# A change to a kernel

A Trainium2 kernel in Tile. Each change is traced through the code before it is run; then its result is given, and at the end why.

## The inputs

From the reference program:

~~~python
kernel_name = 'mk_xattn_ffn_d2_seqx_r4_0d2c97'
~~~

The reference program's inputs, by name, type and shape:

~~~text
x: float32 [4, 512, 256]
ctx_768: float32 [4, 1601, 192]
mask_BxS_bf1: bool [4, 512]
mask_BxS2_bf1: bool [4, 1601]
L0_xattn_Wq: float32 [256, 256]
L0_xattn_bq: float32 [256]
L0_xattn_Wk: float32 [192, 256]
L0_xattn_bk: float32 [256]
L0_xattn_Wv: float32 [192, 256]
L0_xattn_bv: float32 [256]
L0_xattn_Wo: float32 [256, 256]
L0_xattn_bo: float32 [256]
L0_ffn_Wg: float32 [256, 8]
L0_ffn_W11: float32 [8, 256, 512]
L0_ffn_W12: float32 [8, 256, 512]
L0_ffn_W2: float32 [8, 512, 256]
L1_xattn_Wq: float32 [256, 128]
L1_xattn_Wk: float32 [192, 128]
L1_xattn_Wv: float32 [192, 256]
L1_xattn_W_film_in: float32 [256, 512]
L1_xattn_b_film_in: float32 [512]
L1_xattn_W_film_out: float32 [256, 512]
L1_xattn_b_film_out: float32 [512]
L1_xattn_g_norm_in: float32 [256]
L1_xattn_b_norm_in: float32 [256]
L1_xattn_g_norm_out: float32 [256]
L1_xattn_b_norm_out: float32 [256]
L1_xattn_g_ffn: float32 [256]
L1_xattn_b_ffn: float32 [256]
L1_xattn_W1: float32 [256, 1024]
L1_xattn_b1: float32 [1024]
L1_xattn_W2: float32 [1024, 256]
L1_xattn_b2: float32 [256]
L1_xattn_log_dt: float32 [256]
L1_xattn_A_re: float32 [256, 64]
L1_xattn_A_im: float32 [256, 64]
L1_xattn_C_re: float32 [256, 64]
L1_xattn_C_im: float32 [256, 64]
L1_xattn_D_skip: float32 [256]
L1_xattn_mod_gate: float32 []
L1_ffn_Wq: float32 [16, 64, 256]
L1_ffn_Wk: float32 [16, 64, 256]
L1_ffn_Wv: float32 [8, 64, 256]
L1_ffn_Ws: float32 [16, 8, 256]
L1_ffn_Wd: float32 [16, 8, 256]
L1_ffn_Wo: float32 [8, 256, 64]
~~~

## The kernel

This version passes the check below. Parts that the changes do not touch are left out, as marked.

~~~python
import math
from contextlib import ExitStack
import numpy as np
import concourse.bass as bass
import concourse.tile as tile
from concourse import mybir
from concourse.masks import make_identity
from concourse._compat import with_exitstack
F32 = mybir.dt.float32
I32 = mybir.dt.int32
U8 = mybir.dt.uint8
AF = mybir.ActivationFunctionType
ALU = mybir.AluOpType
AX = mybir.AxisListType
PSUM = bass.MemoryType.PSUM
P = 128
B, S, C = 4, 512, 256
NT = B * S // P
QT = S // P
G, CKV = 1601, 192
NG = (G + P - 1) // P
GL = G - (NG - 1) * P
NKV = [(n * 512, min(512, G - n * 512)) for n in range((G + 511) // 512)]
# ... lines 24 to 26 left out
FE, FI = 8, 512
XH, XD, TOPK = 4, 32, 32
XSCALE = 1.0 / math.sqrt(XD)
BIG = float(2.0**100)
# ... lines 31 to 55 left out
    c0 = pool.tile([P, G], F32, name="c0", tag="c0")
    nc.sync.dma_start(c0, a["ctxT"][b, 0:P, :])
    c1 = pool.tile([CKV - P + 1, G], F32, name="c1", tag="c1")
# ... lines 59 to 61 left out
def attend(nc, tc, a, xr, ident, ones, evac, normalized, flag):
    NU = 26
    LEAD = 30
    with ExitStack() as st:
        wp = st.enter_context(tc.tile_pool(name="a_w", bufs=1))
        p1 = st.enter_context(tc.tile_pool(name="a_1", bufs=1))
        p2 = st.enter_context(tc.tile_pool(name="a_2", bufs=2))
        p3 = st.enter_context(tc.tile_pool(name="a_3", bufs=3))
        ps_s = st.enter_context(tc.tile_pool(name="a_s", bufs=3, space=PSUM))
        ps_t = st.enter_context(tc.tile_pool(name="a_t", bufs=3, space=PSUM))
        ps_a = st.enter_context(tc.tile_pool(name="a_a", bufs=1, space=PSUM))
        ps_p = st.enter_context(tc.tile_pool(name="a_p", bufs=1, space=PSUM))
        st.enter_context(tc.manual_schedule(engines={mybir.EngineType.PE}))
# ... lines 75 to 86 left out
        xnT, vs, kTs, qTs, qms, oNs, ous = {}, {}, {}, {}, {}, {}, {}
        def queries_in(b):
            xn = normalized([xr[b * QT + i] for i in range(QT)])
            xnT[b] = p1.tile([P, 2, S], F32, name="xnT", tag="xnT")
            for k in range(2):
                tp = ps_p.tile([P, QT, P], F32, name="tp", tag="pj")
# ... lines 93 to 96 left out
        def values(b, c):
# ... lines 98 to 103 left out
            pv = ps_p.tile([P, 2, C], F32, name="pv", tag="pj")
# ... lines 105 to 116 left out
        def keys(gi, n):
            b, g = divmod(gi, AG)
            c0, c1 = ctx_sb[b]
            if n == 0:
                kTs[gi] = p3.tile([P, G], F32, name="kT", tag="kT")
            o, wd = NKV[n]
            cols = slice(g * P, (g + 1) * P)
            pk = ps_p.tile([P, 512], F32, name="pk", tag="pj")
# ... lines 125 to 130 left out
        def queries(gi):
            b, g = divmod(gi, AG)
            pq = ps_p.tile([P, S], F32, name="pq", tag="pj")
# ... lines 134 to 139 left out
            qTs[gi] = p3.tile([P, S], F32, name="qT", tag="qT")
            nc.vector.tensor_scalar(qTs[gi], pq, w["bq"][:, g : g + 1], AD**-0.5, ALU.add, ALU.mult)
            yield
        def projections(gi):
            b, g = divmod(gi, AG)
            todo = []
# ... lines 146 to 151 left out
        def maxima_mm(gi, u, pair):
            for j in (2 * pair, 2 * pair + 1):
                rows = slice(32 * j, 32 * j + 32)
                pss = ps_s.tile([P, 512], F32, name="pss", tag="pss")
# ... lines 156 to 178 left out
        def shifted(gi):
            tp = ps_p.tile([P, QT, P], F32, name="tp", tag="pj")
# ... lines 181 to 203 left out
        def taken(gi):
# ... lines 205 to 207 left out
            rs = p2.tile([P, 16], F32, name="rs", tag="rs")
# ... lines 209 to 245 left out
        due, todo, now = [], [], []
# ... lines 247 to 255 left out
        late = {}
        def at(t, f):
# ... lines 258 to 307 left out
def attend_any(nc, tc, a, xr, ident, ones, evac, normalized, to_channels):
    with ExitStack() as st:
        wp = st.enter_context(tc.tile_pool(name="g_w", bufs=1))
        p1 = st.enter_context(tc.tile_pool(name="g_1", bufs=1))
        p2 = st.enter_context(tc.tile_pool(name="g_2", bufs=2))
        ps_2 = st.enter_context(tc.tile_pool(name="g_p2", bufs=2, space=PSUM))
        ps_1 = st.enter_context(tc.tile_pool(name="g_p1", bufs=1, space=PSUM))
# ... lines 315 to 336 left out
        for b in range(B):
# ... lines 338 to 342 left out
            for c in range(NG):
                wd = P if c < NG - 1 else GL
                cols = slice(c * P, c * P + wd)
                pv = ps_2.tile([P, C], F32, name="pv", tag="pj")
# ... lines 347 to 349 left out
            for g in range(AG):
                gi = b * AG + g
                cols = slice(g * P, (g + 1) * P)
                kT = p2.tile([P, G], F32, name="kT", tag="kT")
                for o, wd in NKV:
                    pk = ps_2.tile([P, 512], F32, name="pk", tag="pj")
                    nc.tensor.matmul(pk[:, :wd], w["wk0"][:, cols], c0[:, o : o + wd], start=True, stop=False)
                    nc.tensor.matmul(pk[:, :wd], w["wk1"][:, cols], c1[:, o : o + wd], start=False, stop=True)
                    evac(kT[:, o : o + wd], pk[:, :wd])
                pq = ps_2.tile([P, S], F32, name="pq", tag="pj")
                for k in range(2):
                    nc.tensor.matmul(pq, w["wq"][:, k, cols], xnT[:, k, :], start=(k == 0), stop=(k == 1))
                qT = p2.tile([P, S], F32, name="qT", tag="qT")
                nc.vector.tensor_scalar(qT, pq, w["bq"][:, g : g + 1], AD**-0.5, ALU.add, ALU.mult)
                mx = p2.tile([P, QT, 4, 4], F32, name="mx", tag="mx")
                for qt in range(QT):
                    for j in range(4):
                        rows = slice(32 * j, 32 * j + AD)
                        for n, (o, wd) in enumerate(NKV):
                            pss = ps_2.tile([P, 512], F32, name="pss", tag="pss")
                            nc.tensor.matmul(
                                pss[:, :wd], qT[rows, qt * P : (qt + 1) * P], kT[rows, o : o + wd], start=True, stop=True
                            )
                            sc = p2.tile([P, 512], F32, name="sc", tag="sc")
                            nc.vector.tensor_copy(sc[:, :wd], pss[:, :wd])
                            nc.vector.tensor_reduce(mx[:, qt, j, n : n + 1], sc[:, :wd], AX.X, ALU.max)
                            junk = p2.tile([P, 512], F32, name="junk", tag="junk")
                            col = (qt * 4 + j) * len(NKV) + n
                            nc.vector.scalar_tensor_tensor(
                                junk[:, :wd], sc[:, :wd], 1.0, sc[:, :wd], ALU.mult, ALU.not_equal,
# ... lines 380 to 386 left out
                tp = ps_2.tile([P, QT, P], F32, name="tp", tag="pj")
                for qt in range(QT):
                    nc.tensor.transpose(tp[:, qt, :], nm[:, qt, :], ident)
                nmT = p2.tile([P, S], F32, name="nmT", tag="nmT")
                nc.vector.tensor_copy(nmT, tp.rearrange("p a b -> p (a b)"))
                shift = p1.tile([P, 4, S], F32, name="shift", tag="shift")
                for j in range(4):
                    pb = ps_2.tile([P, S], F32, name="pb", tag="pj")
                    nc.tensor.matmul(pb, pick[:, j, :], nmT, start=True, stop=True)
                    nc.vector.tensor_copy(shift[:, j, :], pb)
                for c in range(NG):
                    wd = P if c < NG - 1 else GL
                    pT = p2.tile([P, 4, S], F32, name="pT", tag="pT")
                    for j in range(4):
                        rows = slice(32 * j, 32 * j + AD)
                        pst = ps_2.tile([P, S], F32, name="pst", tag="pss")
                        nc.tensor.matmul(pst[:wd], kT[rows, c * P : c * P + wd], qT[rows, :], start=True, stop=True)
# ... lines 404 to 410 left out
                for j in range(4):
                    to = slice(32 * j, 32 * j + AD + 1)
                    for c in range(NG):
                        wd = P if c < NG - 1 else GL
# ... lines 415 to 419 left out
                nc.scalar.copy(ou, acc)
                pb = ps_2.tile([P, S], F32, name="pb", tag="pj")
# ... lines 422 to 426 left out
        pn = ps_2.tile([P, 1], F32, name="pn", tag="pj")
        nc.tensor.matmul(pn, ones, nan1, start=True, stop=True)
        anynan = p1.tile([P, 1], I32, name="anynan")
        nc.vector.tensor_scalar(anynan, pn, 0.5, None, ALU.is_gt)
        for b in range(B):
# ... lines 432 to 434 left out
            for qt in range(QT):
                po = ps_2.tile([P, C], F32, name="po", tag="pj")
# ... lines 437 to 440 left out
                nc.vector.tensor_tensor(xr[b * QT + qt], po, xr[b * QT + qt], ALU.add)
@with_exitstack
def kernel_body(ctx: ExitStack, tc: tile.TileContext, a: dict, out: bass.AP):
    nc = tc.nc
    const = ctx.enter_context(tc.tile_pool(name="const", bufs=1))
    small = ctx.enter_context(tc.tile_pool(name="small", bufs=3))
    lnp = ctx.enter_context(tc.tile_pool(name="lnp", bufs=5))
# ... lines 448 to 453 left out
    rev_i = const.tile([P, 8], I32, name="rev_i")
# ... lines 455 to 457 left out
    xr = []
    for t in range(NT):
        x_t = const.tile([P, C], F32, name=f"xr{t}", tag=f"xr{t}")
        nc.sync.dma_start(x_t, a["x"][t * P : (t + 1) * P, :])
        xr.append(x_t)
    flip = [0]
    def evac(dst, src):
        flip[0] ^= 1
        if flip[0]:
            nc.scalar.copy(dst, src)
        else:
            nc.vector.tensor_copy(dst, src)
    def ln_stats(srcs):
        n = len(srcs)
        st = small.tile([P, 4, 6], F32, name="ln_st", tag="ln_st")
        mv = small.tile([P, 4, 2], F32, name="ln_mv", tag="ln_mv")
        for i, s in enumerate(srcs):
            nc.vector.bn_stats(st[:, i, :], s)
            nc.vector.bn_aggr(mv[:, i, :], st[:, i, :])
        ve = small.tile([P, 4], F32, name="ln_ve", tag="ln_ve")
        nc.vector.tensor_scalar(ve[:, :n], mv[:, :n, 1], EPS, None, ALU.add)
        rs = small.tile([P, 4], F32, name="ln_rs", tag="ln_rs")
        nc.gpsimd.tensor_tensor(rs[:, :n], ve[:, :n], nhalf[:, :n], ALU.pow)
        return mv, rs
    def normalize(dsts, srcs):
        mv, rs = ln_stats(srcs)
        for i, (d, s) in enumerate(zip(dsts, srcs)):
            nc.vector.tensor_scalar(d, s, mv[:, i, 0:1], rs[:, i : i + 1], ALU.subtract, ALU.mult)
    def normalized(srcs):
        got = [lnp.tile([P, C], F32, name="ln_x", tag="ln_x") for _ in srcs]
        normalize(got, srcs)
        return got
    def to_channels(dst, srcs, psum, tag):
        for k in range(2):
            tp = psum.tile([P, 4, P], F32, name="tp", tag=tag)
            for i, s in enumerate(srcs):
                nc.tensor.transpose(tp[:, i, :], s[:, k * P : (k + 1) * P], ident)
            evac(dst[:, k, :], tp.rearrange("p a b -> p (a b)"))
# ... lines 496 to 518 left out
    flag = const.tile([1, 1], I32, name="flag")
    attend(nc, tc, a, xr, ident, ones, evac, normalized, flag)
    bad = nc.values_load(flag[0:1, 0:1], min_val=0, max_val=1)
    with tc.If(bad > 0):
        attend_any(nc, tc, a, xr, ident, ones, evac, normalized, to_channels)
    mid = ctx.enter_context(ExitStack())
    keep = mid.enter_context(tc.tile_pool(name="keep", bufs=1))
    kT4 = keep.tile([P, 4, C], F32, name="kT4")
    ctT = [keep.tile([P, 2, S], F32, name=f"ctT{b}", tag=f"ctT{b}") for b in range(B)]
    NBK = (2 * B * S + FE * (P - 1)) // P
    with ExitStack() as st:
# ... lines 530 to 547 stand in the diff
        wk0 = p1.tile([P, 2, P], F32, name="xwk0")
        nc.sync.dma_start(wk0, a["x_wk"][0:P, :].rearrange("p (c m) -> p c m", c=2))
        wk1 = p1.tile([CKV - P, 2, P], F32, name="xwk1")
        nc.sync.dma_start(wk1, a["x_wk"][P:, :].rearrange("p (c m) -> p c m", c=2))
        wv0 = p1.tile([P, C], F32, name="xwv0")
        nc.sync.dma_start(wv0, a["x_wv"][0:P, :])
        wv1 = p1.tile([CKV - P, C], F32, name="xwv1")
        nc.sync.dma_start(wv1, a["x_wv"][P:, :])
        tmask = p1.tile([P, NT], U8, name="tmask")
        nc.sync.dma_start(tmask, a["tmask"])
        tm4 = p1.tile([P, NT], F32, name="tm4")
        ts(tm4, tmask, 1.0 / XH, None, ALU.mult)
        cs, kTs, vs, qTs = {}, {}, {}, {}
        def load_ctx2(b):
            c0 = p1.tile([P, G], F32, name="c0", tag="c0")
            nc.sync.dma_start(c0, a["ctxT"][b, 0:P, :])
            c1 = p1.tile([CKV - P, G], F32, name="c1", tag="c1")
            nc.sync.dma_start(c1, a["ctxT"][b, P:CKV, :])
            mrow = p1.tile([P, G], U8, name="mrow", tag="mrow")
            for r in (XD, 64 + XD):
# ... lines 568 to 629 stand in the diff
            sc = scs.pop(k)
            top = small.tile([P, TOPK], F32, name="top", tag="top")
            left = p_x.tile([P, G], F32, name="left", tag="left", bufs=2)
            nb = small.tile([P, 1], F32, name="nb", tag="nb")
            et = small.tile([P, TOPK], F32, name="et", tag="et")
            ssum = small.tile([P, 1], F32, name="ssum", tag="ssum")
            for r in range(TOPK // 8):
                t8 = top[:, 8 * r : 8 * r + 8]
                cur = left if r else sc
                nc.vector.max(t8, cur)
                if r == 0:
                    ts(nb, top[:, 0:1], -XSCALE, None, ALU.mult)
# ... lines 642 to 645 left out
                if r == 0:
                    nc.scalar.activation(sc, sc, AF.Exp, bias=nb, scale=XSCALE)
                yield
            yield
            rs = small.tile([P, 1], F32, name="xrs", tag="xrs")
            nc.vector.reciprocal(rs, ssum)
            tt(rs, rs, tm4[:, t : t + 1], ALU.mult)
            nc.gpsimd.tensor_scalar(left, left, 0.99 * TAKEN, rs, ALU.is_lt, ALU.mult)
            if h == 0:
                acc = accs[t] = p_x.tile([P, G], F32, name="acc", tag="acc", bufs=2)
                nc.gpsimd.tensor_tensor(acc, sc, left, ALU.mult)
            else:
                nc.gpsimd.tensor_tensor(sc, sc, left, ALU.mult)
                nc.gpsimd.tensor_tensor(accs[t], accs[t], sc, ALU.add)
        amTs = {}
        def mean_heads(t):
# ... lines 662 to 680 stand in the diff
                        pc, vs[b][:w, c, k * P : (k + 1) * P], amTs[t][:w, c, :], start=(c == 0), stop=(c == NG - 1)
# ... lines 682 to 695 stand in the diff
        wg = p_s.tile([P, 2, FE], F32, name="wg")
        nc.sync.dma_start(wg, a["f_wg"].rearrange("(k p) e -> p k e", p=P))
        step_i = p_s.tile([P, P], I32, name="step_i")
        nc.gpsimd.iota(step_i, pattern=[[1, P]], base=0, channel_multiplier=0)
        step = p_s.tile([P, P], F32, name="step")
        nc.vector.tensor_copy(step, step_i)
        row_i = p_s.tile([P, 1], I32, name="row_i")
# ... lines 703 to 705 left out
        before = p_s.tile([P, P], F32, name="before")
        ts(before, step, row, None, ALU.is_gt)
        token = p_s.tile([P, NT], F32, name="token")
        ts(token, step[:, 0:NT], float(P), row, ALU.mult, ALU.add)
        u = da = ph = quarter = angle0 = fmax = fmin = None
        def s4_setup():
            nonlocal u, da, ph, quarter, angle0, fmax, fmin
            parts = []
            def s4_tile(name):
# ... lines 715 to 717 left out
                return parts.pop()
# ... lines 719 to 734 left out
            ts(k0, db, 1.0 / TWO_PI, MAGIC, ALU.mult, ALU.add)
            yield
            ts(k0, k0, MAGIC, None, ALU.subtract)
# ... lines 738 to 741 left out
            ts(ph, r0, 1.0 / TWO_PI, None, ALU.mult)
            ts(r0, r0, -PI_IN, PI_IN, ALU.max, ALU.min)
# ... lines 744 to 753 left out
            ts(er, hs, -2.0, 1.0, ALU.mult, ALU.add)
# ... lines 755 to 774 left out
            tt(qi, qi, t0, ALU.subtract)
# ... lines 776 to 780 left out
            tt(dr, dr, t0, ALU.subtract)
            yield
            ts(dr, dr, 2.0, None, ALU.mult)
# ... lines 784 to 787 left out
            ts(di, di, 2.0, None, ALU.mult)
            p128 = s4_tile("p128")
            ts(p128, ph, 128.0, MAGIC, ALU.mult, ALU.add)
            yield
            ts(p128, p128, MAGIC, None, ALU.subtract)
            stt(p128, ph, 128.0, p128, ALU.mult, ALU.subtract)
            zr, zi, f0 = s4_tile("zr"), s4_tile("zi"), s4_tile("f0")
            for n in range(4):
                for z, quarter in ((zr, 0.25), (zi, 0.0)):
                    ts(f0, p128, float(n), quarter, ALU.mult, ALU.add)
                    ts(z, f0, MAGIC, None, ALU.add)
                    stt(z, z, MAGIC, f0, ALU.subtract, ALU.subtract)
                    ts(z, z, 0.4999999, -0.4999999, ALU.min, ALU.max)
# ... lines 801 to 807 left out
                tt(u[top, :, n], t0[top], f0[top], ALU.subtract)
                tt(f0[low], di[low], zr[low], ALU.mult)
                tt(t0[low], dr[low], zi[low], ALU.mult)
                stt(u[low, :, n], t0[low], -1.0, f0[low], ALU.mult, ALU.subtract)
# ... lines 812 to 816 left out
            ts(angle0, quarter, TWO_PI, None, ALU.mult)
            yield
            fmax = p_s.tile([P, 1], F32, name="fmax")
            ts(fmax, quarter, 0.4999997, None, ALU.add)
            fmin = p_s.tile([P, 1], F32, name="fmin")
            ts(fmin, quarter, -0.4999997, None, ALU.add)
        ws, kcs = {}, {}
        def s4_products(m, half):
            pk = ps_2.tile([P, 4, P], F32, name="pk", tag="pss")
            for s in range(4):
                q, t = 2 * half + s // 2, s % 2
                ch = 32 * m + 8 * q
                for j in range(4):
                    nc.tensor.matmul(
                        pk[32 * j : 32 * j + 32, s, :], u[:, ch : ch + 8, :].rearrange("p d n -> p (d n)"),
# ... lines 832 to 834 left out
            nc.scalar.copy(kc, pk)
        def s4_turned(m, half):
            tk = ps_1.tile([P, 4, P], F32, name="tk", tag="pm")
# ... lines 838 to 840 left out
            for s in range(4):
# ... lines 842 to 844 left out
                nc.scalar.copy(kT4[:, :, ch : ch + 4], diagonal.rearrange("p j n -> p n j"))
        def s4_powers():
            todo = []
            for i in range(C // 8):
# ... lines 849 to 869 left out
                ts(w, v, quarter, MAGIC, ALU.add, ALU.add)
                yield
                stt(w, w, MAGIC, v, ALU.subtract, ALU.subtract)
                yield
                ts(w, w, fmax, fmin, ALU.min, ALU.max)
                nc.scalar.activation(w, w, AF.Sin, scale=-TWO_PI, bias=angle0)
                yield
                if todo:
                    yield from todo.pop(0)()
# ... lines 879 to 886 left out
                todo.append(rest)
# ... lines 888 to 896 left out
            yield from todo.pop(0)()
# ... lines 898 to 901 left out
        setup = s4_setup()
        run(keys2(0, 0))
        pg = ps_b.tile([P, NT, FE], F32, name="pg", tag="po", bufs=1)
        for b in range(B):
            xn = p_s.tile([P, QT, C], F32, name="xn", tag="s4", bufs=NSB)
            normalize([xn[:, i, :] for i in range(QT)], [xr[b * QT + i] for i in range(QT)])
            nc.sync.dma_start(xs[b * S : (b + 1) * S, :].rearrange("(i p) c -> p i c", p=P), xn)
            xnT = p_s.tile([P, 2, S], F32, name="xnT", tag="s4", bufs=NSB)
            run(channels(xnT, [xn[:, i, :] for i in range(QT)]))
            for i in range(QT):
                for k in range(2):
                    nc.tensor.matmul(
                        pg[:, b * QT + i, :], xnT[:, k, i * P : (i + 1) * P], wg[:, k, :], start=(k == 0), stop=(k == 1)
                    )
        sm = p_s.tile([P, NT, FE], F32, name="sm")
# ... lines 917 to 923 stand in the diff
        tt(sm, sm, wide(gm), ALU.subtract)
        nc.scalar.activation(sm, sm, AF.Exp)
        nc.vector.tensor_reduce(gm, sm, AX.X, ALU.add)
        nc.vector.reciprocal(gm, gm)
        tt(sm, sm, wide(gm), ALU.mult)
        ms, w2s, on = [], [], []
        cur = sm
        for c in range(2):
            top = p_s.tile([P, NT], F32, name=f"top{c}")
            nc.vector.tensor_reduce(top, cur, AX.X, ALU.max)
            t8 = p_s.tile([P, NT, FE], F32, name="t8", tag="t8")
            tt(t8, cur, wide(top), ALU.is_equal)
            tt(t8, t8, rev.unsqueeze(1).to_broadcast([P, NT, FE]), ALU.mult)
            first = p_s.tile([P, NT], F32, name="first", tag="first")
            nc.vector.tensor_reduce(first, t8, AX.X, ALU.max)
            m = p_s.tile([P, NT, FE], F32, name=f"m{c}")
            tt(m, t8, wide(first), ALU.is_equal)
            stt(m, t8, 0.0, m, ALU.is_gt, ALU.mult)
            if c == 0:
                rest = p_s.tile([P, NT, FE], F32, name="rest")
                stt(rest, m, TAKEN, sm, ALU.mult, ALU.add)
                cur = rest
            ms.append(m)
        both = p_s.tile([P, NT, FE], F32, name="both")
        tt(both, ms[0], ms[1], ALU.add)
        pc = ps_1.tile([P, 2, NT, FE], F32, name="pc", tag="mm")
        flat = both.rearrange("p t e -> p (t e)")
        nc.tensor.matmul(pc[:, 0, :, :].rearrange("p t e -> p (t e)"), before, flat, start=True, stop=True)
        nc.tensor.matmul(pc[:, 1, :, :].rearrange("p t e -> p (t e)"), ones, flat, start=True, stop=True)
        run(keys2(0, 1))
        s0, s1 = [p_s.tile([P, NT, FE], F32, name=n) for n in ("s0", "s1")]
        nc.vector.tensor_copy(s0, pc[:, 1, :, :])
        place = p_s.tile([P, NT, FE], F32, name="place")
        tt(place, pc[:, 0, :, :], s0, ALU.subtract)
        d = 1
        while d < NT:
            nc.vector.tensor_copy(s1[:, 0:d, :], s0[:, 0:d, :])
            tt(s1[:, d:, :], s0[:, d:, :], s0[:, : NT - d, :], ALU.add)
# ... lines 962 to 964 left out
        def blocks_of(dst, n):
            ts(dst, n, 1.0 / P, -0.498, ALU.mult, ALU.add)
            ts(dst, dst, MAGIC, MAGIC, ALU.add, ALU.subtract)
        nb = p_s.tile([P, FE], F32, name="nb_e")
        ts(nb, s0[:, NT - 1, :], float(P - 1), None, ALU.add)
# ... lines 970 to 973 left out
        while d < FE:
# ... lines 975 to 978 left out
        tt(e1, e0, nb, ALU.subtract)
        ts(e1, e1, float(P), None, ALU.mult)
        tt(place, place, e1.unsqueeze(1).to_broadcast([P, NT, FE]), ALU.add)
        be = p_s.tile([P, NBK], F32, name="be")
        ts(be, step[:, 0:NBK], e0[:, 0:1], None, ALU.is_ge)
        for e in range(1, FE):
            stt(be, step[:, 0:NBK], e0[:, e : e + 1], be, ALU.is_ge, ALU.add)
        ts(be, be, float(FE - 1), float(P), ALU.min, ALU.mult)
        ts(be, be, row, None, ALU.add)
        w_at = p_s.tile([P, NBK], I32, name="w_at")
        nc.vector.tensor_copy(w_at, be)
        pt = ps_b.tile([P, NBK], F32, name="pt", tag="po", bufs=1)
        y_at = []
        for c in range(2):
            slot = p_s.tile([P, NT], F32, name=f"slot{c}")
# ... lines 994 to 1000 stand in the diff
            stt(slot, blk, -float(P), slot, ALU.mult, ALU.add)
# ... lines 1002 to 1008 stand in the diff
                rows = p_s.tile([P, 8, P], F32, name="rows", tag="s4", bufs=NSB)
                tt(
                    rows, step.unsqueeze(1).to_broadcast([P, 8, P]),
                    slot[:, 8 * h : 8 * h + 8].unsqueeze(2).to_broadcast([P, 8, P]), ALU.is_equal,
                )
                for i in range(8):
# ... lines 1015 to 1025 stand in the diff
        tt(gm, ws2[0], ws2[1], ALU.add)
        ts(gm, gm, 1e-8, None, ALU.add)
        nc.vector.reciprocal(gm, gm)
        for c in range(2):
            tt(ws2[c], ws2[c], gm, ALU.mult)
        def by_index(dst, src, at):
            nc.gpsimd.indirect_dma_start(
                out=dst, out_offset=None, in_=src, in_offset=bass.IndirectOffsetOnAxis(ap=at, axis=0)
# ... lines 1034 to 1036 left out
        def fetch(i):
            if i >= NBK:
                return
            xg = p_b.tile([P, C], F32, name="xg", tag="xg", bufs=3)
            by_index(xg, xs, x_at[:, i : i + 1])
            got[i] = xg
        def weights(i, n):
            if i < NBK:
                wbs[i, n] = p_b.tile([P, 4 * C], F32, name=f"wb{n}", tag=f"wb{n}", bufs=2)
                by_index(wbs[i, n], a[f"f_w{n}"], w_at[:, i : i + 1])
        def turned(i):
            xg = got.pop(i)
            tp = ps_2.tile([P, 2, P], F32, name="tp", tag="pss")
            for k in range(2):
                nc.tensor.transpose(tp[:, k, :], xg[:, k * P : (k + 1) * P], ident)
            xTs[i] = p_b.tile([P, 2, P], F32, name="xgT", tag="xgT")
            nc.scalar.copy(xTs[i], tp)
        def inner(i, half):
# ... lines 1055 to 1059 left out
            if half == 0:
                sg = hTs[i] = p_b.tile([P, 4, P], F32, name="sg", tag="sg")
# ... lines 1062 to 1064 left out
        def outer(i):
            po = ps_b.tile([P, C], F32, name="po", tag="po", bufs=1)
            hT, wb = hTs.pop(i), wbs.pop((i, 2))
            for c in range(4):
                nc.tensor.matmul(po, hT[:, c, :], wb[:, c * C : (c + 1) * C], start=(c == 0), stop=(c == 3))
            yo = p_b.tile([P, C], F32, name="yo", tag="yo", bufs=3)
# ... lines 1071 to 1077 left out
        run(setup)
        powers = s4_powers()
        def some(n):
            for _ in range(n):
                next(powers, None)
        turned(0)
        for i in range(NBK + 1):
            if i + 1 < NBK:
                turned(i + 1)
            if i < NBK:
# ... lines 1088 to 1090 left out
                outer(i - 1)
                weights(i + 1, 2)
                fetch(i + 2)
            some(2)
            if i < NBK:
                inner(i, 1)
# ... lines 1097 to 1110 stand in the diff
            b, qt, h = k // 16, k // 4 % 4, k % 4
            todo = []
            t = k // 4 - 1
            if h == 1 and 0 <= t < NT:
                todo.append(mean_heads(t))
            if h == 2 and 0 <= t < NT:
                todo.append(contexts(t))
            if b + 1 < B:
                if k % 16 == 4:
# ... lines 1120 to 1133 stand in the diff
                        more = True
                        break
                if n < 2 * TOPK // 8 and k < K:
                    next(vector)
# ... lines 1138 to 1144 stand in the diff
        wp = st.enter_context(tc.tile_pool(name="y_w", bufs=1))
        p1 = st.enter_context(tc.tile_pool(name="y_1", bufs=1))
        p2 = st.enter_context(tc.tile_pool(name="y_2", bufs=2))
        ps_a = st.enter_context(tc.tile_pool(name="y_a", bufs=6, space=PSUM))
        ps_t = st.enter_context(tc.tile_pool(name="y_t", bufs=2, space=PSUM))
        fwd = wp.tile([P, 4, 1024], F32, name="fwd")
        nc.sync.dma_start(fwd, a["dft"].rearrange("(k p) f -> p k f", p=P))
# ... lines 1152 to 1181 left out
        for f in range(4):
# ... lines 1183 to 1188 left out
            nc.scalar.copy(kad[:, f, 1, :], px[:, 0, :])
# ... lines 1190 to 1195 left out
        for b in range(B):
            film = []
            for n, (w, bias) in enumerate(((wfi, bfi), (wfo, bfo))):
                fs = p1.tile([P, QT, C], F32, name=f"fs{n}", tag=f"fs{n}")
                fh = p1.tile([P, QT, C], F32, name=f"fh{n}", tag=f"fh{n}")
                for qt in range(QT):
                    pf = ps_a.tile([P, 2 * C], F32, name="pf", tag="pa")
                    for k in range(2):
                        nc.tensor.matmul(pf, ctT[b][:, k, qt * P : (qt + 1) * P], w[:, k, :], start=(k == 0), stop=False)
# ... lines 1205 to 1207 left out
                film.append((fs, fh))
            xl = p1.tile([P, QT, C], F32, name="xl", tag="xl")
            normalize([xl[:, i, :] for i in range(QT)], [xr[b * QT + i] for i in range(QT)])
            xin = p2.tile([P, QT, C], F32, name="xin", tag="xin")
            normalize([xin[:, i, :] for i in range(QT)], [xl[:, i, :] for i in range(QT)])
# ... lines 1213 to 1217 left out
            for f in range(4):
# ... lines 1219 to 1229 left out
                nc.gpsimd.tensor_tensor(yf[:, f, :], m1[:, 0, :], m2[:, 1, :], ALU.subtract)
# ... lines 1231 to 1234 left out
                py = ps_a.tile([P, C], F32, name="py", tag="pa")
# ... lines 1236 to 1240 left out
            nc.vector.tensor_tensor(xt, xt, xl, ALU.add)
            hn = normalized([xt[:, i, :] for i in range(QT)])
            hT = p1.tile([P, 2, S], F32, name="yhT", tag="yhT")
            for k in range(2):
                tp = ps_t.tile([P, 4, P], F32, name="tp", tag="tp")
                for i in range(QT):
                    nc.tensor.transpose(tp[:, i, :], hn[i][:, k * P : (k + 1) * P], ident)
                nc.vector.tensor_scalar(
                    hT[:, k, :], tp.rearrange("p a b -> p (a b)"), gf[:, k : k + 1], bf[:, k : k + 1], ALU.mult, ALU.add
# ... lines 1250 to 1266 left out
            for i in range(QT):
                nc.gpsimd.tensor_tensor(xr[b * QT + i], xr[b * QT + i], yo[:, i, :], ALU.add)
    mid.close()
    with ExitStack() as st:
        wp = st.enter_context(tc.tile_pool(name="d_w", bufs=1))
        p1 = st.enter_context(tc.tile_pool(name="d_1", bufs=1))
        p2 = st.enter_context(tc.tile_pool(name="d_2", bufs=2))
        p3 = st.enter_context(tc.tile_pool(name="d_3", bufs=3))
        ps_m = st.enter_context(tc.tile_pool(name="d_m", bufs=1, space=PSUM))
        ps_s = st.enter_context(tc.tile_pool(name="d_s", bufs=2, space=PSUM))
        ps_t = st.enter_context(tc.tile_pool(name="d_t", bufs=2, space=PSUM))
        st.enter_context(tc.manual_schedule(engines={mybir.EngineType.PE}))
# ... lines 1279 to 1289 left out
        def inputs(b):
            xn = normalized([xr[b * QT + i] for i in range(QT)])
            xnTs[b] = p2.tile([P, 2, S], F32, name="dxT", tag="dxT")
            for k in range(2):
                tp = ps_m.tile([P, QT, P], F32, name="tpx", tag="mm")
                for i, s in enumerate(xn):
                    nc.tensor.transpose(tp[:, i, :], s[:, k * P : (k + 1) * P], ident)
                nc.scalar.copy(xnTs[b][:, k, :], tp.rearrange("p a b -> p (a b)"))
                yield
        def gates(b):
            gv = p1.tile([P, QT * SH, SE], F32, name="gv", tag="gv")
            go = p1.tile([P, QT * SH, SE], F32, name="go", tag="go")
            for qt in range(QT):
                pg = ps_m.tile([P, 2, SH, SE], F32, name="pg", tag="mm")
# ... lines 1304 to 1308 left out
                nc.scalar.copy(gv[:, qt * SH : (qt + 1) * SH, :], pg[:, 0, :, :])
                nc.scalar.copy(go[:, qt * SH : (qt + 1) * SH, :], pg[:, 1, :, :])
# ... lines 1311 to 1339 left out
        def pair_in(u):
            b, m = divmod(u, NH)
            cols = slice(m * P, (m + 1) * P)
            pq = ps_m.tile([P, S], F32, name="pq", tag="mm")
# ... lines 1344 to 1348 left out
            pk = ps_m.tile([P, S], F32, name="pk", tag="mm")
            for k in range(2):
                nc.tensor.matmul(pk, wk[:, k, cols], xnTs[b][:, k, :], start=(k == 0), stop=(k == 1))
            kT = p2.tile([P, S], F32, name="dkT", tag="dkT")
# ... lines 1353 to 1355 left out
        def outputs(b, it):
            t = b * QT + it
            tp = ps_m.tile([P, 4, P], F32, name="tpa", tag="mm")
# ... lines 1359 to 1376 left out
        def scores(u, it):
            qT, kT = qks[u]
# ... lines 1379 to 1381 left out
            pss = [ps_s.tile([P, S], F32, name="pss", tag="pss") for _ in range(2)]
# ... lines 1383 to 1391 left out
        def transposed(u, c):
            for j in range(2):
                tp = ps_t.tile([P, QT, P], F32, name="tp", tag="tp")
# ... lines 1395 to 1408 left out
        def by_expert(u):
# ... lines 1410 to 1415 left out
            rs = small.tile([P, QT, 2], F32, name="drs", tag="drs")
# ... lines 1417 to 1436 left out
        outs, soon, late = [], [], []
# ... lines 1438 to 1443 left out
        def run(g):
            for _ in g:
                pass
# ... lines 1447 to 1449 left out
        for qt in range(QT):
# ... lines 1451 to 1565 left out
~~~

## The check

Each version is built for the chip and then run in the instruction-level simulator with its race detector on. The run must end, and the outputs must be finite and agree with the reference within bounds. A version can fail by a data race, a semaphore race, a deadlock, NaN or inf, wrong values, a read of memory that it has not written, or a refusal by the build. The simulator fills memory that was never written with NaN and refuses most reads of bytes that still belong to an earlier tile. Tile gives a tile its slot at its first write; tiles of one tag take their slots in the order in which the code first writes them, while other ready work may be reordered; a deadlock over slots is found when the kernel is built.

## Change 1, to the kernel above

~~~diff
--- before.py
+++ after.py
@@ -530,18 +530,30 @@
         p1 = st.enter_context(tc.tile_pool(name="f_1", bufs=1))
         ps_1 = st.enter_context(tc.tile_pool(name="f_p1", bufs=1, space=PSUM))
         ps_2 = st.enter_context(tc.tile_pool(name="f_p2", bufs=2, space=PSUM))
-        st.enter_context(tc.manual_schedule(engines={mybir.EngineType.PE, mybir.EngineType.DVE}))
+        st.enter_context(tc.manual_schedule(engines={mybir.EngineType.PE, mybir.EngineType.DVE, mybir.EngineType.Activation}))
         tt, ts, stt = nc.vector.tensor_tensor, nc.vector.tensor_scalar, nc.vector.scalar_tensor_tensor
         def run(*gs):
             for g in gs:
                 for _ in g:
                     pass
+        second, turn, held = [], {}, []
+        def bank(pool, shape, name, tag):
+            turn[tag] = not turn.get(tag, True)
+            return (second[0] if second and turn[tag] else pool).tile(shape, F32, name=name, tag=tag)
+        def then(f):
+            if second:
+                held.append(f)
+            else:
+                f()
+        def release():
+            while held:
+                held.pop(0)()
         def channels(dst, srcs):
             for k in range(2):
-                tp = ps_1.tile([P, QT, P], F32, name="tp", tag="mm")
+                tp = bank(ps_1, [P, QT, P], "tp", "mm")
                 for i, s in enumerate(srcs):
                     nc.tensor.transpose(tp[:, i, :], s[:, k * P : (k + 1) * P], ident)
-                nc.scalar.copy(dst[:, k, :], tp.rearrange("p a b -> p (a b)"))
+                then(lambda k=k, tp=tp: nc.scalar.copy(dst[:, k, :], tp.rearrange("p a b -> p (a b)")))
                 yield
         wq = p1.tile([P, 2, 2, P], F32, name="xwq")
         nc.sync.dma_start(wq, a["x_wq"].rearrange("(k p) (c m) -> p k c m", p=P, c=2))
@@ -568,62 +580,77 @@
                 nc.sync.dma_start(mrow[r : r + 1, :], a["vmask"][b : b + 1, :])
             cs[b] = (c0, c1, mrow)
         def queries2(b):
-            xl = normalized([xr[b * QT + i] for i in range(QT)])
+            srcs = [xr[b * QT + i] for i in range(QT)]
+            mv, rs = ln_stats(srcs)
+            if second:
+                yield
+                yield
+            xl = [lnp.tile([P, C], F32, name="ln_x", tag="ln_x") for _ in srcs]
+            for i, (d, x) in enumerate(zip(xl, srcs)):
+                ts(d, x, mv[:, i, 0:1], rs[:, i : i + 1], ALU.subtract, ALU.mult)
             xlT = p_x.tile([P, 2, S], F32, name="xlT", tag="xlT")
             yield from channels(xlT, xl)
-            qTs[b] = p_x.tile([P, 2, S], F32, name="xqT", tag="xqT")
+            q = qTs[b] = p_x.tile([P, 2, S], F32, name="xqT", tag="xqT")
             for c in range(2):
-                pq = ps_1.tile([P, 512], F32, name="pq", tag="mm")
+                pq = bank(ps_1, [P, 512], "pq", "mm")
                 for k in range(2):
                     nc.tensor.matmul(pq, wq[:, k, c, :], xlT[:, k, :], start=(k == 0), stop=(k == 1))
-                nc.scalar.copy(qTs[b][:, c, :], pq)
-                for r in (XD, 64 + XD):
-                    nc.gpsimd.memset(qTs[b][r : r + 1, c, :], 1.0)
+                def out(c=c, pq=pq):
+                    nc.scalar.copy(q[:, c, :], pq)
+                    for r in (XD, 64 + XD):
+                        nc.gpsimd.memset(q[r : r + 1, c, :], 1.0)
+                then(out)
                 yield
         def keys2(b, c):
             c0, c1, mrow = cs[b]
-            kTs[b, c] = p1.tile([P, G], F32, name=f"xkT{c}", tag=f"xkT{c}")
+            kT = kTs[b, c] = p1.tile([P, G], F32, name=f"xkT{c}", tag=f"xkT{c}")
             for o, w in NKV:
-                pk = ps_1.tile([P, 512], F32, name="pk", tag="mm")
+                pk = bank(ps_1, [P, 512], "pk", "mm")
                 nc.tensor.matmul(pk[:, :w], wk0[:, c, :], c0[:, o : o + w], start=True, stop=False)
                 nc.tensor.matmul(pk[:, :w], wk1[:, c, :], c1[:, o : o + w], start=False, stop=True)
-                nc.scalar.copy(kTs[b, c][:, o : o + w], pk[:, :w])
-                if o + w == G:
-                    for r in (XD, 64 + XD):
-                        nc.gpsimd.tensor_scalar(
-                            kTs[b, c][r : r + 1, :], mrow[r : r + 1, :], -1.0, BIG, ALU.add, ALU.mult
-                        )
+                def out(o=o, w=w, pk=pk):
+                    nc.scalar.copy(kT[:, o : o + w], pk[:, :w])
+                    if o + w == G:
+                        for r in (XD, 64 + XD):
+                            nc.gpsimd.tensor_scalar(
+                                kT[r : r + 1, :], mrow[r : r + 1, :], -1.0, BIG, ALU.add, ALU.mult
+                            )
+                then(out)
                 yield
         def values2(b):
             c0, c1, _ = cs[b]
             v = vs[b] = p1.tile([P, NG, C], F32, name="xv", tag="xv")
             for c in range(0, NG, 2):
-                pv = ps_1.tile([P, 2, C], F32, name="pv", tag="mm")
+                pv = bank(ps_1, [P, 2, C], "pv", "mm")
                 for i in range(min(2, NG - c)):
                     w = P if c + i < NG - 1 else GL
                     cols = slice((c + i) * P, (c + i) * P + w)
                     nc.tensor.matmul(pv[:w, i, :], c0[:, cols], wv0, start=True, stop=False)
                     nc.tensor.matmul(pv[:w, i, :], c1[:, cols], wv1, start=False, stop=True)
                 if c + 1 < NG:
-                    nc.scalar.copy(v[:, c : c + 2, :], pv)
+                    then(lambda c=c, pv=pv: nc.scalar.copy(v[:, c : c + 2, :], pv))
                 else:
-                    nc.scalar.copy(v[:GL, c, :], pv[:GL, 0, :])
+                    then(lambda c=c, pv=pv: nc.scalar.copy(v[:GL, c, :], pv[:GL, 0, :]))
                 yield
         scs, accs = {}, {}
         def scores2(k):
             b, qt, c = k // 16, k // 4 % 4, k // 2 % 2
+            sc = [p_x.tile([P, G], F32, name="sc", tag="sc", bufs=5) for _ in range(2)]
             for h in range(2):
-                scs[k + h] = p_x.tile([P, G], F32, name="sc", tag="sc", bufs=5)
-            for o, w in NKV:
-                pss = [ps_2.tile([P, 512], F32, name="pss", tag="pss") for _ in range(2)]
+                scs[k + h] = sc[h]
+            for n, (o, w) in enumerate(NKV):
+                pool = second[0] if n % 2 else ps_2
+                pss = [pool.tile([P, 512], F32, name="pss", tag="pss", bufs=2) for _ in range(2)]
                 for h in range(2):
                     rows = slice(64 * h, 64 * h + 64)
                     nc.tensor.matmul(
                         pss[h][:, :w], qTs[b][rows, c, qt * P : (qt + 1) * P], kTs[b, c][rows, o : o + w],
                         start=True, stop=True,
                     )
-                for h in range(2):
-                    nc.scalar.copy(scs[k + h][:, o : o + w], pss[h][:, :w])
+                def out(o=o, w=w, pss=pss):
+                    for h in range(2):
+                        nc.scalar.copy(sc[h][:, o : o + w], pss[h][:, :w])
+                then(out)
                 yield
         def largest(k):
             t, h = k // 4, k % 4
@@ -662,19 +689,19 @@
             amT = amTs[t] = p_x.tile([P, NG, P], F32, name="amT", tag="amT")
             acc = accs.pop(t)
             for c in range(0, NG, 4):
-                pm = ps_1.tile([P, 4, P], F32, name="pm", tag="pm")
+                pm = bank(ps_1, [P, 4, P], "pm", "pm")
                 for i in range(min(4, NG - c)):
                     w = P if c + i < NG - 1 else GL
                     nc.tensor.transpose(pm[:w, i, :], acc[:, (c + i) * P : (c + i) * P + w], ident)
                 if c + 4 <= NG:
-                    nc.scalar.copy(amT[:, c : c + 4, :], pm)
+                    then(lambda c=c, pm=pm: nc.scalar.copy(amT[:, c : c + 4, :], pm))
                 else:
-                    nc.scalar.copy(amT[:GL, c, :], pm[:GL, 0, :])
+                    then(lambda c=c, pm=pm: nc.scalar.copy(amT[:GL, c, :], pm[:GL, 0, :]))
                 yield
         def contexts(t):
             b, qt = divmod(t, QT)
             for k in range(2):
-                pc = ps_1.tile([P, P], F32, name="pc", tag="pm")
+                pc = bank(ps_1, [P, P], "pc", "pm")
                 for c in range(NG):
                     w = P if c < NG - 1 else GL
                     nc.tensor.matmul(
@@ -682,14 +709,14 @@
                     )
                     if c == 6:
                         yield
-                nc.scalar.copy(ctT[b][:, k, qt * P : (qt + 1) * P], pc)
+                then(lambda k=k, pc=pc: nc.scalar.copy(ctT[b][:, k, qt * P : (qt + 1) * P], pc))
                 yield
         load_ctx2(0)
         ex = ExitStack()
         p_b = ex.enter_context(tc.tile_pool(name="f_b", bufs=2))
         p_s = ex.enter_context(tc.tile_pool(name="f_s", bufs=1))
         ps_b = ex.enter_context(tc.tile_pool(name="f_pb", bufs=1, space=PSUM))
-        dram = ex.enter_context(tc.tile_pool(name="f_d", bufs=1, space=bass.MemoryType.DRAM))
+        dram = st.enter_context(tc.tile_pool(name="f_d", bufs=1, space=bass.MemoryType.DRAM))
         xs = dram.tile([B * S, C], F32, name="xs")
         ys = dram.tile([NBK * P, C], F32, name="ys")
         NSB = 10
@@ -917,7 +944,7 @@
         gm = p_s.tile([P, NT], F32, name="gm")
         def wide(v):
             return v.unsqueeze(2).to_broadcast([P, NT, FE])
-        for _ in range(8):
+        for _ in range(14):
             next(setup, None)
         nc.vector.tensor_copy(sm, pg)
         nc.vector.tensor_reduce(gm, sm, AX.X, ALU.max)
@@ -994,7 +1021,7 @@
             blk = p_s.tile([P, NT], F32, name=f"blk{c}")
             tt(t8, ms[c], place, ALU.mult)
             nc.vector.tensor_reduce(slot, t8, AX.X, ALU.add)
-            at = p_s.tile([P, NT], I32, name=f"y_at{c}")
+            at = p1.tile([P, NT], I32, name=f"y_at{c}")
             nc.vector.tensor_copy(at, slot)
             y_at.append(at)
             blocks_of(blk, slot)
@@ -1002,7 +1029,7 @@
             here = p_s.tile([P, NT], F32, name=f"here{c}")
             nc.vector.tensor_reduce(here, ms[c], AX.X, ALU.add)
             tt(here, here, token, ALU.mult)
-            ids = p_s.tile([P, NT, NBK], F32, name="ids", tag="ids")
+            ids = p_s.tile([P, NT, NBK], F32, name="ids", tag="ids", bufs=2)
             tt(ids, step[:, 0:NBK].unsqueeze(1).to_broadcast([P, NT, NBK]), blk.unsqueeze(2).to_broadcast([P, NT, NBK]), ALU.is_equal)
             tt(ids, ids, here.unsqueeze(2).to_broadcast([P, NT, NBK]), ALU.mult)
             for h in range(2):
@@ -1015,11 +1042,13 @@
                     nc.tensor.matmul(
                         pt, rows[:, i, :], ids[:, 8 * h + i, :], start=(c == 0 and h == 0 and i == 0), stop=(c == 1 and h == 1 and i == 7)
                     )
+        for _ in range(8):
+            next(setup, None)
         x_at = p_s.tile([P, NBK], I32, name="x_at")
         nc.vector.tensor_copy(x_at, pt)
         ws2 = []
         for c in range(2):
-            w_c = p_s.tile([P, NT], F32, name=f"w_c{c}")
+            w_c = p1.tile([P, NT], F32, name=f"w_c{c}")
             tt(t8, ms[c], sm, ALU.mult)
             nc.vector.tensor_reduce(w_c, t8, AX.X, ALU.add)
             ws2.append(w_c)
@@ -1097,14 +1126,23 @@
                 weights(i + 2, 1)
             some(3)
         run(powers, values2(0))
-        for t in range(NT):
+        def combined(t):
             for c in range(2):
-                yg = p_b.tile([P, C], F32, name="yg", tag="yg", bufs=4)
+                yg = p1.tile([P, C], F32, name="yg", tag="yg", bufs=4)
                 by_index(yg, ys, y_at[c][:, t : t + 1])
+                yield
                 stt(xr[t], yg, ws2[c][:, t : t + 1], xr[t], ALU.mult, ALU.add)
         ex.close()
         p_x = st.enter_context(tc.tile_pool(name="f_x", bufs=1, reuse_waits="tile"))
-        run(queries2(0), scores2(0))
+        second.append(st.enter_context(tc.tile_pool(name="f_px", bufs=1, space=PSUM, reuse_waits="tile")))
+        now = [combined(t) for t in range(QT)]
+        for _ in range(3):
+            for g in now:
+                next(g, None)
+        for g in (queries2(0), scores2(0)):
+            for _ in g:
+                release()
+        late = [combined(t) for t in range(QT, NT)]
         K = 16 * B
         ended = iter(())
         for k in range(K + 3):
@@ -1120,14 +1158,17 @@
                     load_ctx2(b + 1)
                 if k % 16 == 12:
                     todo.append(keys2(b + 1, 0))
+                if k % 16 == 13:
+                    todo.append(queries2(b + 1))
                 if k % 16 == 14:
-                    todo += [queries2(b + 1), keys2(b + 1, 1)]
+                    todo.append(keys2(b + 1, 1))
             if 0 < b < B and k % 16 == 3:
                 todo.append(values2(b))
             if h % 2 and k + 1 < K:
                 todo.append(scores2(k + 1))
             vector = largest(k) if k < K else iter(())
             for n in range(40):
+                release()
                 more = False
                 for g in todo:
                     if next(g, g) is not g:
@@ -1138,7 +1179,10 @@
                     more = True
                 if n == 0:
                     run(ended)
-                if not more:
+                if n in (2, 4, 6) and late:
+                    if next(late[0], late) is late:
+                        late.pop(0)
+                if not more and not held:
                     break
             ended = vector
     with ExitStack() as st:
~~~

### Trace

1. The hunks in order.
- Setup: `mybir.EngineType.Activation` joins PE and DVE in the manual schedule. `second`, `turn`, `held`, `bank`, `then` and `release` are new. `channels` takes its bank through `bank` and defers its copy.
- `queries2`: split normalisation, two extra yields, `q` captured, copies held. `keys2`, `values2`: the same bank and hold change on tags xkT, xv, mm.
- `scores2`: `pss` alternates between `ps_2` and `second[0]`, and its copies are held.
- `mean_heads`, `contexts`: tag pm through `bank`, copies held.
- `dram` moves from `ex` to `st`. `y_at`, `w_c` and `yg` move to p1. `ids` gets bufs=2. Extra `setup` steps are drawn in two places.
- The tail: `combined` becomes a generator, `f_px` is opened, and 12 `late` generators are fed into the main loop.
- Main loop: `queries2(b + 1)` moves from k % 16 == 14 to 13. `release()` starts each n, and the exit test also asks for `not held`.

2. PSUM banks after `ex.close()`. Printed tags: `ps_1` holds mm and pm (2), `ps_2` holds pss (2), and `f_px` holds mm, pm and pss with bufs=2 (4). That is 8 banks of 8. `ps_b` is closed before `second.append(...)`, so the sum fits exactly, as far as the printed tags go.

3. Is `second[0]` indexed while the list is empty? `scores2` is a generator and is first advanced in `for g in (queries2(0), scores2(0))`, after the append. Before that, `bank` tests `second` and `then` calls f at once, so the early `keys2` and `values2(0)` keep direct copies. No hole there.

4. Does any matmul read a tile whose held copy is not yet traced? `channels` yields after k=1; the driver calls `release()` before the next advance, so both halves of xlT are written before `matmul(pq, ...)`. In the main loop `release()` is the first statement of each n, and the loop cannot exit while `held` is non-empty. The closures bind `c=c, pq=pq`, `o=o, w=w, pk=pk`, and take `q`, `kT`, `sc` from their own generator frame, so late binding does no harm.

5. The combine. `combined(t)` needs three advances: gather 0; stt 0 with gather 1; stt 1 and end. The first four tiles get exactly 3 rounds before `queries2(0)`, with `yg` rotating over bufs=4: the second round rewrites the yg whose stt was traced just before. The late ones get an advance at n = 2, 4, 6, so one token tile per k. Tiles 4 to 7 finish at k = 0 to 3 and all 12 by k = 11, ahead of `queries2(1)` at k = 13. `y_at` and `w_c` now live in p1 and `ys` in a pool of `st`, so they outlive `ex.close()`.

6. Space. NBK = (4096 + 1016) // 128 = 39, so `ids` grows by 16·39·4 = 2496 bytes while `ex` is open. The 4 KiB of yg leaves p_b and enters p1. The total for that phase cannot be formed from the printed lines.

7. The moved call. Which tile does `queries2(1)` write, and who still needs the old one? `q = qTs[b] = p_x.tile(..., tag="xqT")` with `p_x` opened at bufs=1: one slot. The old tile is `qTs[0]`. Scores are appended on odd h: k=11 appends `scores2(12)`, k=13 appends `scores2(14)`, k=15 appends `scores2(16)`. For 14: b = 14 // 16 = 0, qt = 3, c = 1, so its matmuls read `qTs[0]`. That is the last reader of batch 0. Before the change `queries2(1)` came at k = 14, after that reader had been traced. Now both are in the list of k = 13.

8. In which order do they run at k = 13? h = 13 % 4 = 1, so `todo` is [mean_heads(2), queries2(1), scores2(14)], as the `scores2` append comes last. The loop is `for g in todo: if next(g, g) is not g: more = True; break`, so the first unfinished generator takes each n. mean_heads yields 4 times, queries2 2 + 2 + 2 = 6, scores2 4; all fit in 40. `queries2(1)` is thus exhausted before `scores2(14)` starts.

9. Could separate slots or reordering save it? The first write of the new xqT is `nc.scalar.copy(q[:, c, :], pq)` for c=0, on ACT. It needs the only slot, and that slot is freed when all accessors of `qTs[0]` are done, the eight matmuls of `scores2(14)` among them. ACT is now under the manual schedule, so nothing later on ACT may be moved ahead of that copy.

10. Can PE finish the eight matmuls without ACT? NKV has 4 pieces: 512, 512, 512, 65. Piece n=0 uses both `ps_2` pss banks and n=1 both `f_px` pss banks. Piece n=2 asks for the `ps_2` banks again, so it needs the copies `sc[h][:, o : o + w]` of n=0. Those are ACT instructions placed behind the blocked xqT copy. PE stops at n=2, ACT stops at the xqT copy, and each needs the other. The four banks cover half of the work, so the cycle does not depend on timing.

11. Do the other single-slot tiles have the same trouble? `keys2(1, 0)` at k=12 replaces xkT0, last read by `scores2(12)` traced at k=11. `keys2(1, 1)` at k=14 replaces xkT1, last read by `scores2(14)` at k=13. `values2(1)` at k=19 replaces xv, last read by `contexts(3)` at k=18. Those are all in order; only xqT is replaced one step early.

12. Weighing. The banks, closures, combine and lifetimes hold up. The xqT cycle at k = 13 holds on every schedule, since both PE and ACT keep the written order. It is a slot wait that nothing can satisfy, so the forecast is that the build reports a deadlock before any value is computed. Left-out SBUF totals are the only rival, and a small one.

Verdict before the run: it deadlocks (chance of passing: 4 in 100).

### Result

The version deadlocked.

~~~text
DeadlockException: Deadlock detected!
Tile mrow_26306 (needed by I-26307, InstDMACopy from kernel.py::580) is waiting for a slot of tag 'mrow' (without tag= or offset=, a tile's tag is its name) of pool 'f_1' (bufs=1); all of that tag's slots are held by mrow_25324.
Tile c0_26302 (needed by I-26303, InstDMACopy from kernel.py::575) is waiting for a slot of tag 'c0' (without tag= or offset=, a tile's tag is its name) of pool 'f_1' (bufs=1); all of that tag's slots are held by c0_25320.
Tile c1_26304 (needed by I-26305, InstDMACopy from kernel.py::577) is waiting for a slot of tag 'c1' (without tag= or offset=, a tile's tag is its name) of pool 'f_1' (bufs=1); all of that tag's slots are held by c1_25322.
Tile xqT_25911 (needed by I-25915, InstTensorCopy from kernel.py::599) is waiting for a slot of tag 'xqT' (without tag= or offset=, a tile's tag is its name) of pool 'f_x' (bufs=1); all of that tag's slots are held by xqT_25107.
Tile pss_25938 (needed by I-25940, InstMatmult from kernel.py::646) is waiting for a slot of tag 'pss' (without tag= or offset=, a tile's tag is its name) of pool 'f_p2' (bufs=2); all of that tag's slots are held by pss_25926, pss_25927.
If the tiles on a line above must be live at the same time, raise bufs= for their tag or give some of them another tag.
  line 1606, in kernel: with tile.TileContext(nc) as tc:
~~~

## Trying a fix

Steps 7 to 10 found this: xqT_25911 waits for xqT_25107, and pss_25938 for pss_25926 and pss_25927 in f_p2. The c0, c1 and mrow lines are batch 2 loads behind the cycle. Batch 0's last score matmuls must precede queries2(1), which reordering supplies without another slot.

~~~diff
--- before.py
+++ after.py
@@ -1159,6 +1159,4 @@
                 if k % 16 == 12:
                     todo.append(keys2(b + 1, 0))
-                if k % 16 == 13:
-                    todo.append(queries2(b + 1))
                 if k % 16 == 14:
                     todo.append(keys2(b + 1, 1))
@@ -1167,4 +1165,6 @@
             if h % 2 and k + 1 < K:
                 todo.append(scores2(k + 1))
+            if b + 1 < B and k % 16 == 13:
+                todo.append(queries2(b + 1))
             vector = largest(k) if k < K else iter(())
             for n in range(40):
~~~

At k = 13, 29 and 45 the old xqT now has all its matmuls traced before its slot is taken, and the score copies precede the xqT copy on ACT. The 4 + 4 + 6 yields fit in 40 rounds, and scores2(16) still comes later. No tile is added. A second ordering cycle hidden in left-out lines, or a wrong value that the deadlock masked, remains the modest risk. Chance of passing: 86 in 100.

The patched version passed the check.

The pass confirms that tracing `scores2(14)` before `queries2(1)` cures the fault. It proves neither the other hunks one by one nor the patched version on a chip, where it was not run. The call stays at `k % 16 == 13`; only its place ahead of the scores is given up. The cause's "must precede" holds for one xqT slot while ACT keeps the written order: a second slot would also break this wait, at 4096 bytes per partition, untested for space.

## Why change 1 failed

A tile of a one-slot tag can be written only after the old tile's last reader, and that reader can wait for nothing that an in-order engine has been given behind that write. The rule comes from Tile's slot allocation and the written order of PE and ACT. Before the change, `queries2(b + 1)` was appended at `k % 16 == 14`, after that reader was traced, and ACT was outside the manual schedule.

On a chip. The build stops while the instructions are being ordered, so no program exists and nothing reaches a chip.

The trace in hindsight. The deciding steps 7 to 10 hold. Step 7 found the early replacement, step 8 the order within k = 13, and step 10 closed the cycle. Steps 2 and 6 rested on printed tags and a partial space sum. The result reports neither as a fault, and the patched version passes with both sums unchanged. The trace did not predict the three context waits, which went away with the same cycle. It named no second fault, and none showed.

To carry over. When a generator that rewrites a one-slot tile is moved earlier in an interleaved schedule, list the old tile's last reader and the append order in that same trip. If the writer's engine also keeps its written order, check whether that reader waits, directly or through others, for a later instruction of that engine, such as the copy that frees its PSUM bank.
